# A change to a kernel

A Trainium2 kernel in raw Bass. Each change is traced through the code before it is run; then its result is given, and at the end why.

## The inputs

From the reference program:

~~~python
kernel_name = 'mk_xattn_ffn_d1_seqx_r4_fa3e8d'
~~~

The reference program's inputs, by name, type and shape:

~~~text
x: float32 [8, 256, 512]
fside_S2_0: float32 [256]
ctx_2048: float32 [8, 256, 512]
L0_xattn_k: float32 [32, 512]
L0_ffn_gate_w: float32 [8, 512]
L0_ffn_shared_wg: float32 [704, 512]
L0_ffn_shared_wu: float32 [704, 512]
L0_ffn_shared_wd: float32 [512, 704]
L0_ffn_exp_wg: float32 [8, 352, 512]
L0_ffn_exp_wu: float32 [8, 352, 512]
L0_ffn_exp_wd: float32 [8, 512, 352]
~~~

## The kernel

This version passes the check below. Parts that the changes do not touch are left out, as marked.

~~~python
from contextlib import ExitStack
import concourse.bass as bass
from concourse import mybir
ALU = mybir.AluOpType
ACT = mybir.ActivationFunctionType
AX_X = mybir.AxisListType.X
F32 = mybir.dt.float32
F16 = mybir.dt.float16
I32 = mybir.dt.int32
U32 = mybir.dt.uint32
P = 128
B, S, L = 8, 256, 512
NH = 8
H = S // NH
LB = L // P
HG = 8
G = H // HG
RG = HG * NH
TG = B * RG
Q = TG // P
T = B * S
COLS = B * NH * NH
E = 8
FF = 352
FK = -(-FF // P)
SFF = 704
SM = -(-SFF // P)
HALF = SFF % P
SH_GU = LB * 2 * SFF
SH_W = SH_GU + SM * L
SH_PIECE = 1024
SH_PIECES = -(-SH_W // SH_PIECE)
EX_W = 2 * LB * FF + FK * L
EX_PARTS = 4
EX_PIECE = EX_W // EX_PARTS
# ... lines 36 to 41 left out
WS = 256.0
SLOTS = -(-TILES // RING) * RING
CONST_W = 4 * P + 20 + SLOTS + Q + 1
KREV = L + P
def xattn_moe(nc, x, ctx, ctx_hidden, skip, krev, gate_w, shared_w, expert_w, consts, table0, zeros, out):
    scaled = nc.dram_tensor("scaled_filters", [H, KREV], F32).ap()
    filters = bass.AP(scaled.tensor, 0, [[KREV, H], [1, P], [1, L]])
# ... lines 49 to 51 left out
    pair_rows = nc.dram_tensor("pair_rows", [TROWS, L], F32).ap()
    table = nc.dram_tensor("pair_table", [TROWS, 2], I32).ap()
    with ExitStack() as stack:
        def sb(name, shape, dt):
            return stack.enter_context(nc.sbuf_tensor(name, shape, dt))
        def sem(name):
            return stack.enter_context(nc.semaphore(name))
        ps = stack.enter_context(nc.psum_tensor("banks", [P, 8, 512], F32))
        arena = sb("arena", [P, E * EX_W], F32)
        place = [0]
        def carve(words):
            place[0] += words
            return arena[:, place[0] - words:place[0]]
# ... lines 65 to 70 left out
        filt_raw = [carve(L) for _ in range(2)]
        fh = [carve(L // 2).bitcast(F16) for _ in range(2)]
        fl = [carve(L // 2).bitcast(F16) for _ in range(2)]
        ctx_tok = carve(Q * L).rearrange("p (q l) -> p q l", q=Q)
        x_tok2 = carve(Q * L).rearrange("p (q l) -> p q l", q=Q)
        filt_all = prod[0:H, 0:KREV]
        place[0] = E * EX_W - SH_W
        shared_gu = carve(SH_GU)
        shared_d = carve(SH_W - SH_GU)
        gu_h, gu_l = shared_gu[:, 0:SH_GU // 2].bitcast(F16), shared_gu[:, SH_GU // 2:SH_GU].bitcast(F16)
        d_n = SH_W - SH_GU
        d_h, d_l = shared_d[:, 0:d_n // 2].bitcast(F16), shared_d[:, d_n // 2:d_n].bitcast(F16)
        experts = arena[:, :].bitcast(F16)
        x_tok = [sb(f"x_tok{i}", [P, Q, L], F32) for i in range(2)] + [x_tok2]
        normed = sb("normed", [P, Q, L], F32)
        mixT = sb("mixT", [P, LB * TG], F32)
        xfh = sb("xfh", [P, LB, TG], F16)
        xfl = sb("xfl", [P, LB, TG], F16)
        silu = sb("silu", [P, 512], F32)
        hm = sb("hm", [P, 512], F32)
        skipped = hm
        hTh = sb("hTh", [P, SM, TG], F16)
        hTl = sb("hTl", [P, SM, TG], F16)
# ... lines 94 to 99 stand in the diff
        iota8 = con[:, 4 * P:4 * P + 8]
        minus_half = con[:, 4 * P + 8:4 * P + 12]
        first_row = con[:, 4 * P + 12:4 * P + 20]
        tile_no = con[0:1, 4 * P + 20:4 * P + 20 + SLOTS]
        part_no = con[:, CONST_W - 1:CONST_W]
        row_base = con[:, 4 * P + 20 + SLOTS:CONST_W - 1]
# ... lines 106 to 121 left out
        rank = sb("rank", [P, Q, E], F32)
# ... lines 123 to 134 left out
        past, past_n = (mixT[0:1, EX_PIECE + i * SLOTS * E:EX_PIECE + (i + 1) * SLOTS * E]
                        .rearrange("p (t e) -> p t e", e=E) for i in range(2))
        t_start = mixT[0:1, EX_PIECE + 2 * SLOTS * E:EX_PIECE + 2 * SLOTS * E + SLOTS]
# ... lines 138 to 150 left out
        small_in = sem("small_in")
        x_in = [sem(f"x_in{g}") for g in range(G)]
        ctx_in = [sem(f"ctx_in{g}") for g in range(G)]
        cT_in = [sem(f"cT_in{g}") for g in range(G)]
        filt_all_in = sem("filt_all_in")
        filt_scaled = sem("filt_scaled")
# ... lines 157 to 162 stand in the diff
        rows_sent = sem("rows_sent")
        pads_sent = sem("pads_sent")
        pairs_stored = sem("pairs_stored")
        ids_in = [sem(f"ids_in{i}") for i in range(RING)]
        rows_in = [sem(f"rows_in{i}") for i in range(RING)]
        added = sem("added")
# ... lines 169 to 175 left out
        mix_done = sem("mix_done")
# ... lines 177 to 198 left out
        gu_ready = sem("gu_ready")
        silu_ready = sem("silu_ready")
        hm_done = sem("hm_done")
        hh_ready = sem("hh_ready")
        hl_ready = sem("hl_ready")
        down_ready = sem("down_ready")
        base_ready = sem("base_ready")
        piece_h = sem("piece_h")
        shared_l = sem("shared_l")
        piece_l = sem("piece_l")
# ... lines 209 to 224 left out
        bank = [ps[:, i, :] for i in range(8)]
        GATE, UP = bank[4], bank[5]
        def turns_of(name, g):
# ... lines 228 to 232 left out
            elif name == "out":
                for q in range(Q):
                    yield x1_done, Q * g + q + 1
            elif name == "xf":
                for q in range(Q):
                    yield xfl_ready, Q * g + q + 1
                yield score_ready, g + 1
            elif name == "rank":
# ... lines 241 to 249 stand in the diff
            return bank[6 + (n + k) % 2]
        def backwards(v):
            return bass.AP(v.tensor, v.offset + L - 1, [v.ap[0], [-1, L]])
        def heads(v):
            return v.rearrange("p (a r) -> p a r", r=RG)
        def shared_width(i):
            return min(SH_PIECE, SH_W - i * SH_PIECE) if isinstance(i, int) else SH_PIECE
        def shared_piece(i, down, gate_up):
            down_pieces = d_n // SH_PIECE
            if isinstance(i, int) and i < down_pieces:
                return down[:, i * SH_PIECE:(i + 1) * SH_PIECE]
            return gate_up[:, bass.ds((i - down_pieces) * SH_PIECE, shared_width(i))]
# ... lines 262 to 268 stand in the diff
            def load_filter(s, par):
                sp.dma_start(filt_raw[par], filters[bass.ds(s, 1), :, :].rearrange("o p l -> (o p) l")
                             ).then_inc(filt_in[par], 16)
            def next_filter(s, par):
                sp.wait_ge(fl_ready, s - 1)
                load_filter(s, par)
            def load_rows(dst, src, done):
                for b2 in range(2):
                    sp.dma_start(dst[b2 * RG:(b2 + 1) * RG, :, :],
                                 src.rearrange("(q t) r l -> t r q l", t=2)[b2]).then_inc(done, 16)
# ... lines 279 to 283 left out
            def store(dst, src, done):
                for b2 in range(2):
                    sp.dma_start(dst.rearrange("(q t) r l -> t r q l", t=2)[b2],
                                 src[b2 * RG:(b2 + 1) * RG, :, :]).then_inc(done, 16)
            def load_shared(i, par):
                sp.dma_start(stage[par][:, 0:SH_PIECE], shared_w[:, bass.ds(i * SH_PIECE, SH_PIECE)]
                             ).then_inc(stage_in[par], 16)
            def next_shared(i, par):
# ... lines 292 to 302 stand in the diff
            sp.dma_start(filt_all, krev).then_inc(filt_all_in, 16)
            load_hidden(0)
            sp.dma_start(skip_col[:], skip).then_inc(small_in, 16)
            sp.dma_start(gate_raw[:], gate_w).then_inc(small_in, 16)
            load_rows(ctx_tok, ctx_rows[0], ctx_in[0])
# ... lines 308 to 319 left out
            for g in range(G):
                s0 = g * HG
# ... lines 322 to 326 left out
                elif g < G - 1:
# ... lines 328 to 331 left out
                    sp.wait_ge(mix_done, HG * g)
                    load_hidden(g + 1)
                if g > 0:
                    if g == 1:
                        sp.wait_ge(shared_l, SH_PIECES)
                    elif g == 2:
                        sp.wait_ge(rows_sent, 16 * 2 * Q)
# ... lines 339 to 346 left out
                with sp.Fori(0, 2 if g < G - 1 else 1) as j:
# ... lines 348 to 351 left out
                if 0 < g < G - 1:
                    sp.wait_ge(base_ready, Q * g)
                    store(out_rows[g - 1], x_tok[(g - 1) % 3], base_stored)
            sp.wait_ge(rows_sent, 16 * 2 * Q * 2)
            load_piece(0, 0)
# ... lines 357 to 366 stand in the diff
                load_expert(e)
            def load_tile(t, slot):
                r = sp.value_load(tile_row[0:1, bass.ds(t, 1)], min_val=0, max_val=TROWS - P)
                sp.dma_start(xg[slot], pair_rows[bass.ds(r, P), :]).then_inc(rows_in[slot], 16)
                sp.dma_start(ids[slot][:], table[bass.ds(r, P), :]).then_inc(ids_in[slot], 16)
            sp.wait_ge(tiles_ready, 1)
            sp.wait_ge(pads_sent, 16 * E)
            sp.wait_ge(rows_sent, 16 * 2 * Q * G)
# ... lines 375 to 377 left out
            load_expert(E - 1)
            sp.wait_ge(base_ready, Q * G)
            store(out_rows[G - 1], x_tok[(G - 1) % 3], base_stored)
            with sp.Fori(0, TILES // RING - 1) as j:
# ... lines 382 to 391 left out
        def _(pool):
            def outer(s, h, g, par):
                v = heads(vT[g % 2])[:, :, bass.ds(h * NH, NH)]
                c = heads(cT[g % 2])[:, :, bass.ds(h * NH, NH)]
                shape = [P, LB * B, NH, NH]
                nc.gpsimd.tensor_tensor(kv[par].rearrange("p (a i j) -> p a i j", i=NH, j=NH),
# ... lines 398 to 402 left out
            def place(q, k):
                return bass.IndirectOffsetOnAxis(ap=row[:, q, k:k + 1], axis=0)
            def send_rows(g):
                pool.wait_ge(pair_ready, g + 1)
                if g < G - 1:
                    pool.wait_ge(rows_kept, 16 * (g + 1))
                for q in range(Q):
                    for k in range(2):
                        nc.gpsimd.indirect_dma_start(out=pair_rows, out_offset=place(q, k), in_=kept[g][:, q, :],
                                                     in_offset=None).then_inc(rows_sent, 16)
            def send_pads():
                for e in range(E):
                    behind = bass.IndirectOffsetOnAxis(ap=pad_row[:, e:e + 1], axis=0)
# ... lines 416 to 422 left out
            def filter_low(s, par):
                pool.wait_ge(fh_ready, s + 1)
                nc.gpsimd.tensor_tensor(fl[par], backwards(filt_raw[par]), fh[par], ALU.subtract).then_inc(fl_ready, 1)
            def piece(i, par):
                width = shared_width(i)
                pool.wait_ge(piece_h, i + 1)
                nc.gpsimd.tensor_tensor(shared_piece(i, d_l, gu_l), stage[par][:, 0:width], shared_piece(i, d_h, gu_h),
                                        ALU.subtract).then_inc(shared_l, 1)
# ... lines 431 to 438 left out
            piece(0, 0)
            for g in range(G):
                s0 = g * HG
# ... lines 442 to 445 left out
                if g == 0:
                    piece(1, 1)
# ... lines 448 to 450 left out
                if g == 0:
                    piece(2, 0)
                elif g >= 2:
                    send_pairs()
                with pool.Fori(0, 2) as j:
                    for u in range(2):
                        pool.wait_ge(kvl_ready, s0 + 3 + 2 * j + u)
                        outer(s0 + 4 + 2 * j + u, 4 + 2 * j + u, g, u)
                        if g == 0:
                            piece(3 + 2 * j + u, (1 + u) % 2)
# ... lines 461 to 463 left out
                if g < G - 1:
                    pool.wait_ge(tokT_done, Q * (g + 2))
                    pool.wait_ge(cT_in[g + 1], 16)
                    for h in range(2):
                        pool.wait_ge(kvl_ready, s0 + HG + h - 1)
                        outer(s0 + HG + h, h, g + 1, h)
                        filter_low(s0 + HG + h, h)
                if g == 0:
# ... lines 472 to 480 stand in the diff
            send_pairs()
            def add_tile(t, slot):
                pool.wait_ge(r_y, t + 1)
                if not isinstance(t, int) or t > 0:
                    pool.wait_ge(added, 16 * t)
                pool.sem_inc(pool_passed, 1)
                pool.wait_ge(base_stored, 32 * G)
                nc.gpsimd.indirect_dma_start(
                    out=out, out_offset=bass.IndirectOffsetOnAxis(ap=ids[slot][:, 0:1], axis=0),
                    in_=yg[slot], in_offset=None, compute_op=ALU.add).then_inc(added, 16)
            add_tile(0, 0)
            with pool.Fori(0, (TILES - 3) // RING) as j:
# ... lines 493 to 497 left out
        def _(pe):
            turn = [0]
            def take():
                k = turn[0]
                turn[0] += 1
# ... lines 503 to 510 stand in the diff
                    last = nc.tensor.matmul(dst, wl, xh, start=False, stop=(k == n - 1))
                return last
            def convolve(s, par, first=False):
                pe.wait_ge(kvl_ready, s + 1)
                pe.wait_ge(fl_ready, s + 1)
                for n in range(LB):
                    if not first:
                        pe.wait_ge(prod_done, LB * s - LB + 1 + n)
                    last = split_products(
                        bank[n],
                        lambda m: (fh[par][:, (n - m) * P:(n - m + 1) * P], fl[par][:, (n - m) * P:(n - m + 1) * P]),
                        lambda m: (kvh[par][:, m * COLS:(m + 1) * COLS], kvl[par][:, m * COLS:(m + 1) * COLS]), n + 1)
                    last.then_inc(conv_ready, 1)
            def transpose_tile(dst, src, done):
                for lb in range(LB):
                    last = nc.tensor.transpose(dst[:, lb * P:(lb + 1) * P], src(lb), ident)
                last.then_inc(done, 1)
# ... lines 528 to 536 left out
            def mix_out(g):
                pe.wait_ge(mix_done, HG * (g + 1))
                for q in range(Q):
                    transpose_tile(take(), lambda lb: mixT[:, lb * TG + q * P:lb * TG + (q + 1) * P], outT_ready)
            def normed_out(g, q):
                t = take()
                pe.wait_ge(xf_ready, Q * g + q + 1)
                transpose_tile(t, lambda lb: normed[:, q, lb * P:(lb + 1) * P], xfT_ready)
            def logits(g):
# ... lines 546 to 548 left out
                for q in range(Q):
                    last = split_products(
# ... lines 551 to 553 left out
                last.then_inc(logit_ready, 1)
            def ranks(g):
                t = take()
                pe.wait_ge(picked_ready, g + 1)
                for q in range(Q + 1):
                    for k in range(q):
                        last = nc.tensor.matmul(t[:, q * E:(q + 1) * E], ones, picked[:, k, :],
                                                start=(k == 0), stop=(k == Q - 1))
                    if q < Q:
                        nc.tensor.matmul(t[:, q * E:(q + 1) * E], before, picked[:, q, :], start=(q == 0), stop=True)
                last.then_inc(rank_ready, 1)
            def gate_up(g, m, banks=(GATE, UP), ahead=0):
                pe.wait_ge(hm_done, SM * g + m + 1 - ahead)
                if g > 0:
                    pe.wait_ge(base_ready, Q * g)
                for half, dst in enumerate(banks[0:1] if half_tile(m) else banks):
                    def weights(lb):
                        c = bass.ds(lb * 2 * SFF + half * (SFF - HALF) + m * P, P)
                        return gu_h[:, c], gu_l[:, c]
# ... lines 573 to 587 stand in the diff
            skip_sum(0, 0)
            skip_sum(0, 1)
            for g in range(G):
                s0 = g * HG
                convolve(s0, 0, first=(g == 0))
                if g == 1:
                    for q in range(Q):
                        skip_sum(1, q)
                if g > 0:
                    mix_out(g - 1)
                convolve(s0 + 1, 1)
                if g == 1:
                    pe.wait_ge(shared_l, SH_PIECES)
                if g > 0:
                    normed_out(g - 1, 0)
                    normed_out(g - 1, 1)
# ... lines 604 to 607 left out
                if g > 0:
                    normed_out(g - 1, 2)
                    normed_out(g - 1, 3)
# ... lines 611 to 613 left out
                    prepare(1)
                convolve(s0 + 3, 1)
                if g > 0:
                    gate_up(g - 1, 1)
                with pe.Fori(0, 2) as j:
                    for u in range(2):
# ... lines 620 to 628 stand in the diff
                    skip_sum(g + 1, 0)
                    down(g - 1, 2)
                    skip_sum(g + 1, 1)
# ... lines 632 to 644 stand in the diff
            def need_of(t):
                return pe.value_load(tile_need[0:1, t:t + 1], min_val=EX_PARTS, max_val=E * EX_PARTS)
            pe.wait_ge(prod_done, LB * H)
            pairs_of_banks = ((GATE, UP), (bank[0], bank[1]))
            gate_up(G - 1, 0)
            ranks(G - 1)
            with pe.Fori(0, (SM - 2) // 2) as j:
                for u in range(2):
                    gate_up(G - 1, 1 + 2 * j + u, pairs_of_banks[(1 + u) % 2], 1)
            gate_up(G - 1, SM - 1, pairs_of_banks[(SM - 1) % 2], 1)
            def tile_in(t, slot, n):
                pe.wait_ge(rows_in[slot], 16 * n)
                transpose_tile(bank[2], lambda lb: xg[slot][:, lb * P:(lb + 1) * P], r_xT)
# ... lines 658 to 664 left out
            def tile_gate_up(t, par, w):
                pe.wait_ge(r_xl, t + 1)
                for half in range(2):
                    last = split_products(
                        bank[half][:, 0:FF],
                        lambda lb: (xgh[par][:, lb * P:(lb + 1) * P], xgl[par][:, lb * P:(lb + 1) * P]),
                        lambda lb: (experts[:, bass.ds(w + (half * LB + lb) * FF, FF)],
                                    experts[:, bass.ds(w + EX_W + (half * LB + lb) * FF, FF)]), LB)
                last.then_inc(r_gu, 1)
            def tile_hidden(t):
                pe.wait_ge(r_hm, t + 1)
                for k in range(FK):
                    c = min(k * P, FF - P)
                    last = nc.tensor.transpose(bank[3][:, k * P:(k + 1) * P], hm[:, c:c + P], ident)
                last.then_inc(r_hT, 1)
            def tile_down(t, w):
                pe.wait_ge(r_hl, t + 1)
                if not isinstance(t, int) or t > 0:
                    pe.wait_ge(r_y, t)
                last = split_products(
                    bank[4],
                    lambda k: (hgh[:, k * P:(k + 1) * P], hgl[:, k * P:(k + 1) * P]),
                    lambda k: (experts[:, bass.ds(w + 2 * LB * FF + k * L, L)],
                               experts[:, bass.ds(w + EX_W + 2 * LB * FF + k * L, L)]), FK)
                last.then_inc(r_down, 1)
            pe.wait_ge(piece_l, first_need)
# ... lines 691 to 693 left out
            for t in range(1, RING + 1):
                w, need = weights_of(t), need_of(t)
                pe.wait_ge(piece_l, need)
# ... lines 697 to 702 left out
            pe.wait_ge(piece_l, E * EX_PARTS)
            with pe.Fori(1, (TILES - 3) // RING) as j:
# ... lines 705 to 718 left out
        def _(act):
            def high_parts(s, par, n, reuse=True):
                act.wait_ge(filt_in[par], 16 * n)
                if reuse:
                    act.wait_ge(conv_ready, LB * s - LB)
                nc.scalar.activation(fh[par], backwards(filt_raw[par]), ACT.Copy).then_inc(fh_ready, 1)
                act.wait_ge(kv_ready, s + 1)
                nc.scalar.activation(kvh[par], kv[par], ACT.Copy).then_inc(kvh_ready, 1)
            def layer_norm(src, done):
                for q in range(Q):
                    nc.scalar.activation(normed[:, q, :], src[:, q, :], ACT.Identity, bias=shift[:, q:q + 1],
                                         scale=rstd[:, q:q + 1]).then_inc(done, 1)
# ... lines 731 to 738 left out
            def turned(g):
                if g >= 2:
                    act.wait_ge(mix_done, HG * (g - 1))
# ... lines 742 to 749 left out
            def normed_high(g, tiles=range(Q)):
                if g > 0:
                    act.wait_ge(gu_ready, SM * g)
                for q in tiles:
                    act.wait_ge(xfT_ready, Q * g + q + 1)
                    nc.scalar.copy(xfh[:, :, q * P:(q + 1) * P],
                                   turn_bank("xf", g, q).rearrange("p (a t) -> p a t", a=LB)).then_inc(xfh_ready, 1)
            def scores(g):
                act.wait_ge(logit_ready, g + 1)
                nc.scalar.activation(score[:], turn_bank("xf", g, Q)[:, 0:Q * E].rearrange("p (q e) -> p q e", e=E),
                                     ACT.Sigmoid, scale=1 / WS).then_inc(score_ready, 1)
            def gated(g, m, gate=GATE):
                act.wait_ge(gu_ready, SM * g + m + 1)
                p = slice(0, HALF if half_tile(m) else P)
                nc.scalar.activation(silu[p, :], gate[p, :], ACT.Silu, scale=1 / WS).then_inc(silu_ready, 1)
                act.wait_ge(hm_done, SM * g + m + 2)
# ... lines 766 to 784 stand in the diff
            nc.scalar.activation(gate_h[:], gate_raw[:], ACT.Copy, scale=WS).then_inc(gate_split_h, 1)
            values(0)
            turned(0)
            high_parts(0, 0, 1, reuse=False)
            for g in range(G):
                s0 = g * HG
                high_parts(s0 + 1, 1, s0 // 2 + 1, reuse=(g > 0))
                if g == 0:
                    shared(0, 0, 1)
                high_parts(s0 + 2, 0, s0 // 2 + 2)
                if g == 0:
                    shared(1, 1, 1)
# ... lines 797 to 800 left out
                if g == 0:
                    values(1)
                    turned(1)
                    shared(2, 0, 2)
                else:
                    normed_high(g - 1, range(2, Q))
                    scores(g - 1)
                    gated(g - 1, 0)
                with act.Fori(0, 2) as j:
                    for u in range(2):
                        if g == 0:
                            shared(3 + 2 * j + u, (1 + u) % 2, j + 2 + u)
                        high_parts(s0 + 4 + 2 * j + u, u, s0 // 2 + 3 + j)
                        if g > 0:
                            gated(g - 1, 1 + 2 * j + u)
                if g > 0:
                    gated(g - 1, SM - 1)
                if g < G - 1:
                    if g > 0:
                        values(g + 1)
                        turned(g + 1)
                    high_parts(s0 + HG, 0, s0 // 2 + HG // 2 + 1)
                if g == 0:
# ... lines 824 to 842 stand in the diff
            act.wait_ge(base_stored, 32 * (G - 1))
            for e in range(E - 3, E):
                if e == E - 2:
                    tile_high(0, 0)
                elif e == E - 1:
                    act.wait_ge(down_ready, Q * G)
                expert(e)
            def tile_silu(t):
                act.wait_ge(r_gu, t + 1)
                nc.scalar.activation(silu[:, 0:FF], bank[0][:, 0:FF], ACT.Silu, scale=1 / WS).then_inc(r_silu, 1)
            def tile_out(t, slot, n):
                act.wait_ge(ids_in[slot], 16 * n)
                act.wait_ge(r_down, t + 1)
                if not isinstance(t, int) or t >= RING:
                    act.wait_ge(added, 16 * (t - RING + 1))
                nc.scalar.activation(yg[slot], bank[4], ACT.Copy, scale=ids[slot][:, 1:2].bitcast(F32)
                                     ).then_inc(r_y, 1)
            def tile_hidden_high(t):
                act.wait_ge(r_hT, t + 1)
                nc.scalar.copy(hgh, bank[3][:, 0:FK * P]).then_inc(r_hh, 1)
# ... lines 863 to 872 left out
            with act.Fori(1, (TILES - 3) // RING) as j:
# ... lines 874 to 887 left out
        def _(dve):
# ... lines 889 to 894 left out
            def low_parts(s, par):
                dve.wait_ge(kvh_ready, s + 1)
                nc.vector.tensor_tensor(kvl[par], kv[par], kvh[par], ALU.subtract).then_inc(kvl_ready, 1)
            def finish(s, h, g):
                products(s, h, g)
                total(s, h)
            def products(s, h, g):
                if not isinstance(s, int) or s > 0:
                    dve.wait_ge(mix_done, s)
                for n in range(LB):
                    dve.wait_ge(conv_ready, LB * s + n + 1)
                    c = heads(cT[g % 2])[:, n * B:(n + 1) * B, bass.ds(h * NH, NH)]
                    nc.vector.tensor_tensor(
                        prod[:, n * COLS:(n + 1) * COLS].rearrange("p (b i j) -> p b i j", i=NH, j=NH),
                        bank[n].rearrange("p (b i j) -> p b i j", i=NH, j=NH),
                        c[:, :, :, None].to_broadcast([P, B, NH, NH]), ALU.mult).then_inc(prod_done, 1)
            def total(s, h):
                dve.wait_ge(prod_done, LB * s + LB)
                nc.vector.tensor_reduce(heads(mixT)[:, :, bass.ds(h * NH, NH)],
                                        prod.rearrange("p (a i j) -> p a j i", i=NH, j=NH), AX_X, ALU.add
                                        ).then_inc(mix_done, 1)
# ... lines 916 to 919 left out
            def shift_by(done):
                nc.vector.scalar_tensor_tensor(out=shift[:], in0=meanvar[:, :, 0], scalar=-1.0, in1=rstd[:],
                                               op0=ALU.mult, op1=ALU.mult).then_inc(done, 1)
# ... lines 923 to 943 left out
            def normed_low(g, tiles=range(Q)):
                for q in tiles:
                    dve.wait_ge(xfh_ready, Q * g + q + 1)
                    c = slice(q * P, (q + 1) * P)
                    nc.vector.tensor_tensor(xfl[:, :, c], turn_bank("xf", g, q).rearrange("p (a t) -> p a t", a=LB),
                                            xfh[:, :, c], ALU.subtract).then_inc(xfl_ready, 1)
# ... lines 950 to 962 left out
            def pairs(g):
                t = turn_bank("rank", g, 0)
                if g > 0:
                    dve.wait_ge(pairs_stored, 16 * 2 * Q * g)
                    dve.wait_ge(rows_sent, 16 * 2 * Q * g)
                dve.wait_ge(rank_ready, g + 1)
                link(nc.vector.tensor_tensor(rank[:], t[:, 0:Q * E].rearrange("p (q e) -> p q e", e=E),
                                             next_row[:, None, :].to_broadcast([P, Q, E]), ALU.add))
                nc.vector.tensor_tensor(next_row[:], next_row[:], t[:, Q * E:(Q + 1) * E], ALU.add
                                        ).then_inc(rank_used, 1)
                for k in range(2):
                    i = nc.vector.tensor_tensor(rankhot[:, :, k, :], onehot[:, :, k, :], rank[:], ALU.mult)
                    link(i)
                link(nc.vector.tensor_reduce(rowf[:], rankhot[:], AX_X, ALU.add))
                link(nc.vector.tensor_copy(row[:], rowf[:]),
                     nc.vector.tensor_scalar(pad_row[:], next_row[:], part_no, None, ALU.add),
                     nc.vector.tensor_scalar(tok_ids[:], row_base, float(RG * g), None, ALU.add),
                     nc.vector.tensor_tensor(wsum[:], top[:, :, 0], top[:, :, 1], ALU.add))
                link(nc.vector.tensor_scalar(wsum[:], wsum[:], 1e-20, None, ALU.add))
                link(nc.vector.reciprocal(winv[:], wsum[:]))
                link(nc.vector.tensor_tensor(wtop[:], top[:, :, 0:2], winv[:, :, None].to_broadcast([P, Q, 2]), ALU.mult))
                link(nc.vector.tensor_scalar(pair[:, :, :, 1].bitcast(F32), wtop[:], ROUTE_SCALE / WS, None, ALU.mult),
                     nc.vector.tensor_copy(pair[:, :, 0, 0], tok_ids[:]))
                nc.vector.tensor_copy(pair[:, :, 1, 0], tok_ids[:]).then_inc(pair_ready, 1)
            def tile_table():
# ... lines 988 to 1001 left out
                link(nc.vector.tensor_tensor(t_row[:], t_row[:], t_start, ALU.subtract),
                     nc.vector.tensor_scalar(tile_w[:], t_exp[:], float(E - 1), float(2 * EX_W), ALU.min, ALU.mult))
                link(nc.vector.tensor_scalar(t_exp[:], t_exp[:], float(E - 1), None, ALU.min))
                link(nc.vector.tensor_scalar(tile_need[:], t_exp[:], float(EX_PARTS), float(EX_PARTS), ALU.mult, ALU.add))
                nc.vector.tensor_scalar(tile_row[:], t_row[:], float(E * EROWS // P), float(P), ALU.min, ALU.mult
                                        ).then_inc(tiles_ready, 1)
            def gated(g, m, up=UP):
                dve.wait_ge(silu_ready, SM * g + m + 1)
                if not isinstance(m, int) or SM * g + m > 0:
                    dve.wait_ge(hl_ready, SM * g + m)
                p = slice(0, HALF if half_tile(m) else P)
                if half_tile(m):
                    up = GATE[HALF:2 * HALF, :]
                nc.vector.scalar_tensor_tensor(out=hm[p, :], in0=up, scalar=1 / WS, in1=silu[p, :], op0=ALU.mult,
                                               op1=ALU.mult).then_inc(hm_done, 1)
                dve.wait_ge(hh_ready, SM * g + m + 1)
                one = "p o t -> p (o t)"
                nc.vector.tensor_tensor(hTl[p, bass.ds(m, 1), :].rearrange(one), hm[p, :],
                                        hTh[p, bass.ds(m, 1), :].rearrange(one), ALU.subtract).then_inc(hl_ready, 1)
            def add_shared(g, q):
                dve.wait_ge(down_ready, Q * g + q + 1)
                r = x_tok[g % 3][:, q, :]
                nc.vector.scalar_tensor_tensor(out=r, in0=bank[4 + q % 2], scalar=1 / WS, in1=r, op0=ALU.mult,
                                               op1=ALU.add).then_inc(base_ready, 1)
            def mixed(g):
                for q in range(Q):
                    dve.wait_ge(outT_ready, Q * g + q + 1)
                    r = x_tok[g % 3][:, q, :]
                    nc.vector.scalar_tensor_tensor(out=r, in0=turn_bank("out", g, q), scalar=1 / WS, in1=r,
# ... lines 1031 to 1048 stand in the diff
            dve.wait_ge(const_in, 16)
            nc.vector.tensor_copy(next_row[:], first_row).then_inc(hm_done, 1)
            dve.wait_ge(gate_split_h, 1)
            nc.vector.scalar_tensor_tensor(out=gate_l[:], in0=gate_raw[:], scalar=WS, in1=gate_h[:], op0=ALU.mult,
                                           op1=ALU.subtract).then_inc(gate_split_l, 1)
            skip_product(0, 0)
# ... lines 1055 to 1058 left out
            for g in range(G):
                s0 = g * HG
                low_parts(s0 + 1, 1)
                products(s0, 0, g)
                if g == 0:
                    total(s0, 0)
                else:
                    if g == 1:
# ... lines 1067 to 1072 stand in the diff
                    normed_low(g - 1, range(0, 2))
                total(s0 + 1, 1)
                if g == 0:
                    skip_term(0, 2)
                    skip_term(0, 3)
                    values(1)
                else:
                    low_parts(s0 + 3, 1)
                    normed_low(g - 1, range(2, Q))
# ... lines 1082 to 1084 left out
                if g > 0:
                    pick(g - 1)
                    gated(g - 1, 0)
                with dve.Fori(0, 2) as j:
                    for u in range(2):
# ... lines 1090 to 1092 left out
                        if g > 0:
                            gated(g - 1, 1 + 2 * j + u)
                if g == 0:
                    low_parts(s0 + HG, 0)
                finish(s0 + HG - 1, HG - 1, g)
                if g == 0:
                    skip_product(1, 0)
                    skip_term(1, 0)
# ... lines 1101 to 1108 stand in the diff
                    add_shared(g - 1, 0)
                    add_shared(g - 1, 1)
                    skip_product(g + 1, 0)
                    skip_term(g + 1, 0)
                    add_shared(g - 1, 2)
                    skip_term(g + 1, 1)
                    skip_term(g + 1, 2)
# ... lines 1116 to 1139 stand in the diff
                    tile_table()
            def tile_low(t, par):
                dve.wait_ge(r_xh, t + 1)
                nc.vector.tensor_tensor(xgl[par], bank[2], xgh[par], ALU.subtract).then_inc(r_xl, 1)
            for e in range(E - 3, E):
                if e == E - 2:
                    tile_low(0, 0)
                expert(e)
# ... lines 1148 to 1150 left out
            def tile_gated(t):
                dve.wait_ge(r_silu, t + 1)
                nc.vector.scalar_tensor_tensor(out=hm[:, 0:FF], in0=bank[1][:, 0:FF], scalar=1 / WS,
                                               in1=silu[:, 0:FF], op0=ALU.mult, op1=ALU.mult).then_inc(r_hm, 1)
            def tile_hidden_low(t):
                dve.wait_ge(r_hh, t + 1)
                nc.vector.tensor_tensor(hgl, bank[3][:, 0:FK * P], hgh, ALU.subtract).then_inc(r_hl, 1)
# ... lines 1158 to 1160 left out
            with dve.Fori(0, (TILES - 3) // 2) as j:
# ... lines 1162 to 1171 left out
def constants():
# ... lines 1173 to 1188 left out
    return con, table, np.zeros((P, L), np.float32)
def kernel(x, fside_S2_0, ctx_2048, L0_xattn_k, L0_ffn_gate_w, L0_ffn_shared_wg, L0_ffn_shared_wu, L0_ffn_shared_wd,
# ... lines 1191 to 1194 left out
    def rows(w, n):
# ... lines 1196 to 1209 left out
    last = np.concatenate([np.zeros((E, L, FK * P - FF), ed.dtype), ed[:, :, whole:]], -1)
    ed = np.concatenate([ed[:, :, 0:whole], last], -1)
    t = lambda w: np.swapaxes(w, -1, -2)
    arrays = {
# ... lines 1214 to 1217 left out
        "gate_w": rows(a["gate"].T, LB),
        "shared_w": padded(np.concatenate([rows(sd, SM), rows(gu, LB)], -1), SH_PIECES * SH_PIECE),
        "expert_w": np.concatenate([rows(t(a["eg"]), LB), rows(t(a["eu"]), LB), rows(t(ed), FK)], -1),
# ... lines 1221 to 1225 left out
    out = nc.dram_tensor("out", (T + P, L), F32, kind="ExternalOutput").ap()
    xattn_moe(nc, *args, out)
    r = run_bass_kernel_spmd(nc, [arrays], core_ids=[0])
    return r.results[0]["out"][0:T].reshape(B, S, L)
~~~

## The check

Each version is built for the chip and then run in the instruction-level simulator with its race detector on. The run must end, and the outputs must be finite and agree with the reference within bounds. A version can fail by a data race, a semaphore race, a deadlock, NaN or inf, wrong values, a read of memory that it has not written, or a refusal by the build. The simulator fills memory that was never written with NaN and refuses most reads of bytes that still belong to an earlier tile.

## Change 1, to the kernel above

~~~diff
--- before.py
+++ after.py
@@ -94,6 +94,11 @@
         stages = sb("stages", [P, 2 * EX_PIECE], F32)
         stage = [stages[:, 0:EX_PIECE], stages[:, EX_PIECE:2 * EX_PIECE],
                  x_tok[1].rearrange("p q l -> p (q l)")[:, 0:EX_PIECE], mixT[:, 0:EX_PIECE]]
+        early = [e * EX_W + EX_W for e in range(3)]
+        def raw_piece(e, c):
+            if isinstance(e, int) and 1 <= e <= 2:
+                return arena[:, early[e] + c * EX_PIECE:early[e] + (c + 1) * EX_PIECE]
+            return stage[c]
         kept = [stages[:, 0:Q * L].rearrange("p (q l) -> p q l", q=Q)] * 2 + [ctx_tok, normed]
         con = sb("con", [P, CONST_W], F32)
         ident, block8, before, ones = (con[:, i * P:(i + 1) * P] for i in range(4))
@@ -157,6 +162,7 @@
         filt_stored = sem("filt_stored")
         filt_in = [sem(f"filt_in{i}") for i in range(2)]
         stage_in = [sem(f"stage_in{i}") for i in range(RING)]
+        early_in = [[sem(f"early_in{e}{c}") for c in range(EX_PARTS)] for e in range(1, 3)]
         init_done = sem("init_done")
         base_stored = sem("base_stored")
         rows_kept = sem("rows_kept")
@@ -241,9 +247,10 @@
                 yield rank_used, g + 1
         turn_order = [("prep", 0)]
         for g in range(G):
-            turn_order += [("out", g - 1), ("xf", g - 1), ("rank", g - 1)] if g > 0 else []
+            turn_order += [("out", g - 1), ("xf", g - 1)] if g > 0 else []
+            turn_order += [("rank", g - 1)] if 0 < g < G - 1 else []
             turn_order += [("prep", g + 1)] if g < G - 1 else []
-        turn_order += [("out", G - 1), ("xf", G - 1), ("rank", G - 1)]
+        turn_order += [("out", G - 1), ("rank", G - 2), ("xf", G - 1), ("rank", G - 1)]
         turn_read = [t for name, g in turn_order for t in turns_of(name, g)]
         def turn_bank(name, g, k):
             n = sum(len(list(turns_of(*w))) for w in turn_order[:turn_order.index((name, g))])
@@ -262,7 +269,8 @@
         def half_tile(m):
             return isinstance(m, int) and m == 0
         def pieces_after(m):
-            return {1: [(3, 0), (3, 1)], 2: [(3, 2), (3, 3)], 3: [(4, 0), (4, 1)], SM - 1: [(4, 2), (4, 3)]}.get(m, [])
+            first = EX_PARTS * 2 + 3 * (m - 1)
+            return [divmod(i, EX_PARTS) for i in range(first, min(first + 3, EX_PARTS * 5)) if m > 0]
         block = stack.enter_context(nc.Block())
         @block.sync
         def _(sp):
@@ -292,11 +300,13 @@
                 sp.wait_ge(shared_l, i - 1)
                 load_shared(i, par)
             def load_piece(e, c):
-                sp.dma_start(stage[c], expert_w[bass.ds(e, 1), :, c * EX_PIECE:(c + 1) * EX_PIECE]
-                             .rearrange("e p n -> (e p) n")).then_inc(stage_in[c], 16)
+                done = early_in[e - 1][c] if isinstance(e, int) and 1 <= e <= 2 else stage_in[c]
+                sp.dma_start(raw_piece(e, c), expert_w[bass.ds(e, 1), :, c * EX_PIECE:(c + 1) * EX_PIECE]
+                             .rearrange("e p n -> (e p) n")).then_inc(done, 16)
             def load_expert(e):
+                before = 0 if isinstance(e, int) and e == 3 else e - 1
                 for c in range(EX_PARTS):
-                    sp.wait_ge(piece_l, (e - 1) * EX_PARTS + c + 1)
+                    sp.wait_ge(piece_l, before * EX_PARTS + c + 1)
                     load_piece(e, c)
             load_rows(x_tok[0], x_rows[0], x_in[0])
             sp.dma_start(con[:], consts).then_inc(const_in, 16)
@@ -357,10 +367,14 @@
             load_piece(0, 1)
             sp.wait_ge(base_stored, 32 * 2)
             load_piece(0, 2)
+            sp.wait_ge(mix_done, H)
+            for c in range(EX_PARTS):
+                load_piece(1, c)
             sp.wait_ge(outT_ready, Q * G)
             load_piece(0, 3)
-            with sp.Fori(1, 4) as e:
-                load_expert(e)
+            for c in range(EX_PARTS):
+                load_piece(2, c)
+            load_expert(3)
             sp.wait_ge(base_ready, Q * (G - 1))
             store(out_rows[G - 2], x_tok[(G - 2) % 3], base_stored)
             with sp.Fori(4, E - 1) as e:
@@ -472,9 +486,10 @@
                     piece(7, 1)
                     piece(8, 0)
                     pool.wait_ge(init_done, 48)
-                else:
+                elif g < G - 1:
                     send_rows(g - 1)
             inverse_root(2 * G - 1)
+            send_rows(G - 2)
             send_pairs()
             send_rows(G - 1)
             send_pads()
@@ -503,8 +518,8 @@
                 if k >= 2:
                     pe.wait_ge(*turn_read[k - 2])
                 return bank[6 + k % 2]
-            def split_products(dst, w, x, n):
-                for k in range(n):
+            def split_products(dst, w, x, n, first=0, end=None):
+                for k in range(first, end or n):
                     (wh, wl), (xh, xl) = w(k), x(k)
                     nc.tensor.matmul(dst, wh, xh, start=(k == 0), stop=False)
                     nc.tensor.matmul(dst, wh, xl, start=False, stop=False)
@@ -573,15 +588,19 @@
                     last = split_products(dst, weights, lambda lb: (xfh[:, lb, :], xfl[:, lb, :]), LB)
                 last.then_inc(gu_ready, 1)
             def down(g, q):
-                if q == 0:
-                    pe.wait_ge(hl_ready, SM * (g + 1))
                 if q >= 2:
                     pe.wait_ge(base_ready, Q * g + q - 1)
                 rows = [slice(0, HALF if half_tile(k) else P) for k in range(SM)]
-                last = split_products(
-                    bank[4 + q % 2],
-                    lambda k: (hTh[rows[k], k, q * P:(q + 1) * P], hTl[rows[k], k, q * P:(q + 1) * P]),
-                    lambda k: (d_h[rows[k], k * L:(k + 1) * L], d_l[rows[k], k * L:(k + 1) * L]), SM)
+                terms = (bank[4 + q % 2],
+                         lambda k: (hTh[rows[k], k, q * P:(q + 1) * P], hTl[rows[k], k, q * P:(q + 1) * P]),
+                         lambda k: (d_h[rows[k], k * L:(k + 1) * L], d_l[rows[k], k * L:(k + 1) * L]), SM)
+                if q == 0:
+                    pe.wait_ge(hl_ready, SM * (g + 1) - 1)
+                    split_products(*terms, end=SM - 1)
+                    pe.wait_ge(hl_ready, SM * (g + 1))
+                    last = split_products(*terms, first=SM - 1)
+                else:
+                    last = split_products(*terms)
                 last.then_inc(down_ready, 1)
             pe.wait_ge(const_in, 16)
             prepare(0)
@@ -620,9 +639,8 @@
                         convolve(s0 + 4 + 2 * j + u, u)
                         if g > 0:
                             gate_up(g - 1, 2 + 2 * j + u)
-                if g > 0:
+                if 0 < g < G - 1:
                     ranks(g - 1)
-                if 0 < g < G - 1:
                     down(g - 1, 0)
                     down(g - 1, 1)
                     prepare(g + 1)
@@ -632,13 +650,16 @@
                     skip_sum(g + 1, 2)
                     down(g - 1, 3)
                     skip_sum(g + 1, 3)
+            mix_out(G - 1)
             down(G - 2, 0)
             down(G - 2, 1)
-            mix_out(G - 1)
+            ranks(G - 2)
             down(G - 2, 2)
+            normed_out(G - 1, 0)
+            normed_out(G - 1, 1)
             down(G - 2, 3)
-            for q in range(Q):
-                normed_out(G - 1, q)
+            normed_out(G - 1, 2)
+            normed_out(G - 1, 3)
             logits(G - 1)
             def weights_of(t):
                 return pe.value_load(tile_w[0:1, bass.ds(t, 1)], min_val=0, max_val=(E - 1) * 2 * EX_W)
@@ -766,19 +787,24 @@
                 if g > 0:
                     act.wait_ge(down_ready, Q * g)
                 nc.scalar.copy(hTh[p, bass.ds(m, 1), :].rearrange("p o t -> p (o t)"), hm[p, :]).then_inc(hh_ready, 1)
-            def piece(dst, par, n, width, scaled_too=False):
+            def expert(e, *parts):
+                for c in parts or range(EX_PARTS):
+                    high = experts[:, e * (2 * EX_W) + c * EX_PIECE:e * (2 * EX_W) + (c + 1) * EX_PIECE]
+                    if 2 <= e <= 3 and c == 0:
+                        act.wait_ge(piece_l, EX_PARTS * e)
+                    if e == 4 and c == 0:
+                        act.wait_ge(rows_sent, 16 * 2 * Q * (G - 1))
+                    if 1 <= e <= 2:
+                        act.wait_ge(early_in[e - 1][c], 16)
+                    else:
+                        shared = len(range(c, SH_PIECES, 2)) if c < 2 else 0
+                        act.wait_ge(stage_in[c], 16 * (shared + max(e - 1, 1)))
+                    nc.scalar.activation(high, raw_piece(e, c), ACT.Copy, scale=WS).then_inc(piece_h, 1)
+            def shared(i, par, n):
                 act.wait_ge(stage_in[par], 16 * n)
-                raw = stage[par][:, 0:width]
-                high = nc.scalar.activation(dst, raw, ACT.Copy, scale=WS)
-                if scaled_too:
-                    high = nc.scalar.activation(raw, raw, ACT.Copy, scale=WS)
-                high.then_inc(piece_h, 1)
-            def expert(e, parts=range(EX_PARTS)):
-                for c in parts:
-                    shared = len(range(c, SH_PIECES, 2)) if c < 2 else 0
-                    piece(experts[:, bass.ds(e * (2 * EX_W) + c * EX_PIECE, EX_PIECE)], c, shared + e + 1, EX_PIECE)
-            def shared(i, par, n):
-                piece(shared_piece(i, d_h, gu_h), par, n, shared_width(i), True)
+                raw = stage[par][:, 0:shared_width(i)]
+                nc.scalar.activation(shared_piece(i, d_h, gu_h), raw, ACT.Copy, scale=WS)
+                nc.scalar.activation(raw, raw, ACT.Copy, scale=WS).then_inc(piece_h, 1)
             act.wait_ge(filt_all_in, 16)
             nc.scalar.activation(filt_all, filt_all, ACT.Copy, scale=WS).then_inc(filt_scaled, 1)
             act.wait_ge(small_in, 32)
@@ -824,19 +850,18 @@
                     shared(7, 1, 4)
                     shared(8, 0, 5)
             act.wait_ge(mix_done, H)
-            expert(0)
+            expert(0, 0, 1, 2)
             feed_norm(G - 1)
             normed_high(G - 1)
-            expert(1)
+            expert(0, 3)
+            expert(1, 0, 1)
             scores(G - 1)
+            expert(1, 2, 3)
             gates = (GATE, bank[0])
-            expert(2)
-            gated(G - 1, 0)
-            act.wait_ge(rows_sent, 16 * 2 * Q * (G - 1))
-            for m in range(1, SM):
+            for m in range(SM):
                 gated(G - 1, m, gates[m % 2])
                 for e, c in pieces_after(m):
-                    expert(e, [c])
+                    expert(e, c)
             def tile_high(t, par):
                 act.wait_ge(r_xT, t + 1)
                 nc.scalar.copy(xgh[par], bank[2]).then_inc(r_xh, 1)
@@ -1031,18 +1056,17 @@
                                                    op0=ALU.mult, op1=ALU.add).then_inc(x1_done, 1)
                 dve.wait_ge(x1_done, Q * (g + 1))
                 moments(x_tok[g % 3])
-                if g < G - 1:
-                    total(HG * (g + 1), 0)
+            def mixed_shift(g):
                 dve.wait_ge(rstd_ready, (2 * g + 2 if g < G - 1 else 2 * G - 1) + 1)
                 shift_by(shift_ready)
             def expert_piece(e, c):
                 at = e * (2 * EX_W) + c * EX_PIECE
                 dve.wait_ge(piece_h, SH_PIECES + e * EX_PARTS + c + 1)
                 nc.vector.scalar_tensor_tensor(
-                    out=experts[:, bass.ds(at + EX_W, EX_PIECE)], in0=stage[c], scalar=WS,
+                    out=experts[:, bass.ds(at + EX_W, EX_PIECE)], in0=raw_piece(e, c), scalar=WS,
                     in1=experts[:, bass.ds(at, EX_PIECE)], op0=ALU.mult, op1=ALU.subtract).then_inc(piece_l, 1)
-            def expert(e, parts=range(EX_PARTS)):
-                for c in parts:
+            def expert(e, *parts):
+                for c in parts or range(EX_PARTS):
                     expert_piece(e, c)
             value_moments(0)
             values(0)
@@ -1067,6 +1091,8 @@
                         skip_term(1, 2)
                         skip_term(1, 3)
                     mixed(g - 1)
+                    total(s0, 0)
+                    mixed_shift(g - 1)
                 low_parts(s0 + 2, 0)
                 products(s0 + 1, 1, g)
                 if g > 0:
@@ -1101,8 +1127,8 @@
                     skip_term(1, 1)
                 else:
                     gated(g - 1, SM - 1)
-                    pairs(g - 1)
                     if g < G - 1:
+                        pairs(g - 1)
                         value_moments(g + 1)
                         values(g + 1)
                 if 0 < g < G - 1:
@@ -1116,24 +1142,26 @@
                     low_parts(s0 + HG, 0)
                     add_shared(g - 1, 3)
                     skip_term(g + 1, 3)
-            for c in range(EX_PARTS - 1):
-                expert_piece(0, c)
+            mixed(G - 1)
             add_shared(G - 2, 0)
+            mixed_shift(G - 1)
             add_shared(G - 2, 1)
-            mixed(G - 1)
+            pairs(G - 2)
+            expert(0, 0, 1)
             add_shared(G - 2, 2)
+            expert(0, 2)
+            normed_low(G - 1, range(0, 2))
             add_shared(G - 2, 3)
-            normed_low(G - 1)
-            expert_piece(0, EX_PARTS - 1)
-            expert_piece(1, 0)
+            normed_low(G - 1, range(2, Q))
+            expert(0, 3)
+            expert(1, 0, 1)
             pick(G - 1)
-            expert(1, range(1, EX_PARTS))
-            expert(2)
+            expert(1, 2, 3)
             ups = (UP, bank[1])
-            gated(G - 1, 0)
-            pairs(G - 1)
-            for m in range(1, SM):
+            for m in range(SM):
                 gated(G - 1, m, ups[m % 2])
+                if m == 0:
+                    pairs(G - 1)
                 for e, c in pieces_after(m):
                     expert_piece(e, c)
                 if m == 3:
~~~

### Trace

1. Hunks in order.
   - (a) `early`/`raw_piece` place raw experts 1 and 2 in arena words.
   - (b) Eight semaphores `early_in`.
   - (c) `turn_order` moves rank 2 after out 3, touching banks 6 and 7.
   - (d) `pieces_after` takes three pieces per m.
   - (e) `load_piece`/`load_expert` get new targets and a new wait for expert 3.
   - (f) The SP tail loads expert 1 after `mix_done`, then expert 2, then expert 3.
   - (g) Pool moves `send_rows(G - 2)` out of the loop.
   - (h) `split_products` gets `first`/`end`.
   - (i) `down(g, 0)` waits on `hl_ready` twice, the first time one lower; bank 4.
   - (j) The PE loop and tail are reordered.
   - (k) ACT `expert`/`shared` are rewritten and its tail reordered.
   - (l) DVE `mixed` is split, `total(s0, 0)` moves to the caller, and its tail is reordered.

2. Constants: LB = 4, Q = 4, G = 4, H = 32, SM = 6, SFF = 704, HALF = 64, EX_W = 2*4*352 + 3*512 = 4352, EX_PIECE = 1088, arena 34816 words. Expert e finally fills words 4352e to 4352(e+1), high half first. `early[1]` = 8704 and `early[2]` = 13056, so raw expert 1 lies on expert 2's place and raw expert 2 on expert 3's.

3. Is raw expert 1 overwritten before it is used? Expert 2's first high write waits `piece_l` >= 8, which is experts 0 and 1 with their low parts done. Expert 3's first waits 12. DVE writes each low part only after the matching `piece_h`, behind that ACT wait. Both overlaps are closed by `act.wait_ge(piece_l, EX_PARTS * e)`.

4. What lived in words 8704 to 17408 before? The carve lines ahead of the filters are left out. The sizes of the views used (two each of vT, cT and kv at 2048 words, two each of kvh and kvl at 1024, prod at 2048) would put `ctx_tok` near 20480, but the order is unseen. The convolution buffers themselves are finished at `sp.wait_ge(mix_done, H)`, since the last `total` follows every product, convolution and outer product. The new `rows_sent` wait at e == 4 fits `ctx_tok` in experts 4 and 5. No fault shows in the printed lines.

5. Staging counts. Expert 3 reuses `stage[c]` after expert 0: SP waits `piece_l` >= c + 1. ACT waits 16*(shared + max(e-1, 1)): e = 0 gives shared + 1, e = 3 gives shared + 2, e = 4 gives shared + 3. These match expert loads 1, 2 and 3 on that semaphore, and each load after the first of them waits for the previous piece's low part. Expert 4 in the Fori has a non-int `e`, so it waits 12 + c + 1. This agrees.

6. Pieces: m = 1 gives 8, 9, 10; m = 2 gives 11, 12, 13; m = 3 gives 14 to 16; m = 4 gives 17 to 19; m = 5 starts at 20 and is empty. m = 0 is guarded by `if m > 0`. Experts 2, 3 and 4 come out in order on both ACT and DVE.

7. Turn order against PE takes. At g = 3 the order is out 2, xf 2, then out 3 (4 turns), rank 2, xf 3 (5 turns), rank 3. The PE tail takes `mix_out(3)`, `ranks(2)`, four `normed_out(3, q)`, logits, `ranks(3)`, which is the same order. The third take of out 3 waits `x1_done` 13, supplied by `mixed(G - 1)`, first in DVE's tail. No cycle appears there.

8. Now hunk (i). Old: `pe.wait_ge(hl_ready, SM * (g + 1))` before any write of `bank[4]`. New: `pe.wait_ge(hl_ready, SM * (g + 1) - 1)`, then `split_products(*terms, end=SM - 1)` into `bank[4 + q % 2]`, which for q = 0 is `bank[4]`, that is `GATE`. Only afterwards comes the full wait. For the hT operands this is sound: k = 0..4 need tiles 0..4, and k = 5 follows the second wait. The destination is another matter: who still reads `bank[4]`?

9. Tile m = 5 goes through `GATE, UP = bank[4], bank[5]`. `gate_up(g, 5)` writes both banks and increments `gu_ready`. ACT `gated(g, 5)` then waits `gu_ready` >= 6g + 6 and runs `nc.scalar.activation(silu[p, :], gate[p, :], ...)` with gate = bank 4. The increment that proves this read finished is `silu_ready`, then `hm_done`, then `hl_ready` 6g + 6. The old wait carried that proof. The new first wait of 6g + 5 carries only tile 4.

10. Run for outer g = 1, token group 0. The PE loop trips are m = 2, 3, 4, 5. `gate_up(0, 5)` waits `hm_done` >= 6; with the initial increment from `next_row`, that is tiles 0 to 4. DVE, after hm of tile 4, waits `hh_ready` 5 and writes hTl, giving `hl_ready` = 5. On DVE this precedes its wait for `silu_ready` 6. So `hl_ready` = 5 is reachable while silu of tile 5 has not begun.

11. Does anything between `gate_up(0, 5)` and `down(0, 0)` on PE order the read? After the Fori comes `ranks(0)`. Its take waits `turn_read[k - 2]`, and the turn two back is xf's fourth, `xfl_ready` 4. It also waits `picked_ready` 1. Both come from DVE work before `gated(0, 0)`: `normed_low` and `pick(0)`. Neither involves silu of tile 5. Then `down(0, 0)` waits `hl_ready` >= 5 and issues a matmul with `start=True` on bank 4, all partitions. No path from ACT's read of bank 4 reaches it.

12. Timing is no shield either. The ranks matmuls are eight columns wide and few, while the ACTIVATE of 512 columns starts only once `gu_ready` fires and takes several hundred nanoseconds. The Trainium skill's page on PSUM states that two engines on one bank and quadrant at once raise PSUM_COLLISION, TensorE write against ScalarE read included, and that software must guard it by semaphore.

13. Does the same hold elsewhere? At g = 2 `down(1, 0)` follows the same path: `hl_ready` 11, silu of tile 11 unordered. In the tail, `mix_out(3)` precedes `down(2, 0)` and its third take waits `x1_done` 13, which DVE reaches after hm of group 2's tile 5, so that instance is ordered. For `down(3, 0)` the last tile uses `pairs_of_banks[1]`, banks 0 and 1, and tile 4's reads of banks 4 and 5 are covered by `hl_ready` 23. The fault therefore sits in the two middle groups only.

14. Remaining places, briefly. `mixed(g)` once held `total(HG*(g+1), 0)`; it now stands in the caller at s0 = 8g, the same index. `pairs(G - 2)` waits `rank_ready` 3 from `ranks(2)`, which follows `down(2, 1)`; the base wait of `down(2, 2)` is met by `add_shared(2, 0)`, issued earlier on DVE. `send_rows(G - 2)` on Pool waits `pair_ready` 3 after its `inverse_root`, whose moments DVE issues in `mixed(G - 1)`. Neither closes a cycle.

15. Weighing: hunk (i) drops an order that the bank reuse needs. It is met first at g = 1, where PE's write to bank 4 and ACT's read of it are unordered on every schedule. That precedes the tail, where most of the other changes act. Wrong silu values could follow, but the race detector should speak first. The forecast is a data race on PSUM bank 4 between `down(0, 0)` and `gated(0, 5)`.

Verdict before the run: it fails with a data race (chance of passing: 4 in 100).

### Result

The version failed with a data race.

~~~text
PsumBankConflict: PSUM bank conflict (core 0): PE WRITE(banks) and the earlier Activation READ(banks) both use PSUM bank 4, partitions 0-31, and nothing orders them: the earlier instruction is Activation instruction #88 and engine PE is only synchronized with Activation instructions through #87.
Prior Instruction I-6786 : ACT Activation wait:S[gu_ready]>=6 out=[dt.float32@silu_set:[[512, 128], [1, 512]]] in=[dt.float32@banks_set+2048:[[4096, 128], [1, 512]], 0, 0.00390625, 0] func=ActivationFunctionType.Silu  update:S[silu_ready]++1
Current Instruction I-2225 :  PE Matmult wait:S[hl_ready]>=5 out=[dt.float32@banks_set+2048:[[4096, 128], [1, 512]]] in=[dt.float16@arena_set+63488:[[69632, 64], [1, 512]], dt.float16@hTh_set:[[3072, 64], [1, 128]]] start_tensor_calc=True stop_tensor_calc=False tile_size=(64, 128) tile_position=(0, 0) 
~~~

## Trying a fix

Steps 8 to 11 found this fault: the PE write that waits `hl_ready` >= 5 is `down(0, 0)`, and Activation #88, waiting `gu_ready` >= 6, is tile 5's silu read of bank 4. A repair can wait for that read's `silu_ready` increment; `down(1, 0)` shares the line.

~~~diff
--- before.py
+++ after.py
@@ -597,4 +597,5 @@
                 if q == 0:
                     pe.wait_ge(hl_ready, SM * (g + 1) - 1)
+                    pe.wait_ge(silu_ready, SM * (g + 1))
                     split_products(*terms, end=SM - 1)
                     pe.wait_ge(hl_ready, SM * (g + 1))
~~~

The sixth `silu_ready` of the group comes from the read of bank 4 itself, and `hl_ready` 6g + 5 still covers the five hT tiles. The full `hl_ready` wait already implied this count, so no new cycle arises, and later silus need later PE work. `down(g, 1)` writes bank 5 after the full wait. The remaining risk is a second fault in the reordered tail or early expert loads, partly resting on unseen lines. Chance of passing: 85 in 100.

The patched version passed the check.

The run confirms the missing order; the patched version was not run on a chip. It cures the fault and keeps the early first matmuls, giving up their overlap with tile 5's silu. "The sixth `silu_ready` of the group comes from the read of bank 4 itself" is false for group 3: `gates[5 % 2]` is `bank[0]`, so the added wait orders more there than bank 4 needs. No other place to mend shows; no run tested the other hunks alone.

## Why change 1 failed

The wait before the first matmul of `down(g, 0)` guarded more than hT. Tile 5's low part follows its hm, which follows its silu, so the old count also proved that ACT and DVE had finished reading `GATE` and `UP`. The rule is on the PSUM page of the Trainium skill: a TensorE write against a ScalarE read needs a semaphore by bank and quadrant. The chip would be exposed whenever the two overlap; not run there.

The trace in hindsight. The forecast was right, and steps 8 to 11 decided it. The two middle groups of step 13 are outer g = 1 and 2, which carry token groups 0 and 1. Its tail claim holds. Step 4 rested on left-out carve lines, and step 14's `inverse_root` link on a left-out body. The patched version, which adds only one wait, settles those doubts for the simulator.

To carry over. When a semaphore wait is lowered to start a PSUM accumulation earlier, check which other engines' reads and writes of the destination bank that wait also proved finished, not just whether the operands are ready.
